# Graph convolution with batch normalisation and a top-2 expert feed-forward layer

A Trainium2 kernel in raw Bass, and a series of changes to it. Each change is traced through the code, then its result is given.

The kernel aggregates neighbour rows with one-hot matmuls over sorted edge windows, or 125 edges at a time in a general fallback arm taken when `verdict` is not zero. It then applies a two-layer transform with batch statistics, adds the input, normalises rows, and routes each row to two of eight experts. Routed rows are sorted into 128-row tiles, and 57 tiles pass through two expert matmul stages with high and low half-precision parts. SyncE loads tiles, TensorE transposes and multiplies, ScalarE applies Gelu, VectorE splits and scales, and GpSimd splits weights and scatters results. Buffers and PSUM banks alternate by tile, and counting semaphores order every hand-over.

## The inputs

The reference program's inputs, by name, type and shape:

~~~text
x: float32 [3125, 256]
src: int32 [53125]
dst: int32 [53125]
L0_gnn_W1: float32 [256, 512]
L0_gnn_b1: float32 [512]
L0_gnn_g1: float32 [512]
L0_gnn_bt1: float32 [512]
L0_gnn_W2: float32 [512, 256]
L0_gnn_b2: float32 [256]
L0_gnn_g2: float32 [256]
L0_gnn_bt2: float32 [256]
L0_gnn_eps_gin: float32 []
L0_ffn_Wr: float32 [256, 8]
L0_ffn_br: float32 [8]
L0_ffn_ln_g: float32 [8, 256]
L0_ffn_ln_b: float32 [8, 256]
L0_ffn_W1: float32 [8, 256, 1024]
L0_ffn_b1: float32 [8, 1024]
L0_ffn_W2: float32 [8, 1024, 256]
L0_ffn_b2: float32 [8, 256]
~~~

## The kernel

This version passes the check below. Parts that the changes do not touch are left out, as marked.

~~~python
from contextlib import ExitStack
import numpy as np
import concourse.bass as bass
from concourse import mybir
F32 = mybir.dt.float32
F16 = mybir.dt.float16
I32 = mybir.dt.int32
U32 = mybir.dt.uint32
ALU = mybir.AluOpType
ACT = mybir.ActivationFunctionType
AX = mybir.AxisListType
N, D, E = 3125, 256, 53125
P = 125
C = N // P
G, S = 5, 5
XG = 4
HID = 2 * D
X, H = 8, 1024
EPS = 1e-5
BW, BJ = 16, 8
NB = C * BJ
HB = NB // 2
U = 3
WIN = U * P
PITCH = 25
NWIN = (E - WIN) // PITCH + 1
EROW = E // P
SEG = EROW // PITCH
KEY = BW * C
WSCALE = 64.0
MAGIC = 12582912.0
PIECES = [(500 * i, min(500, N - 500 * i)) for i in range(7)]
T = 128
CAP = -(-(N + T) // T) * T
NT = -(-2 * N // T) + X
TAB = NT + 3
SPARE = TAB - (-(-2 * N // T))
ROW = D + 1
# ... lines 39 to 41 left out
NV = V_GB1 + 18
PARTS = 4 * X
EARLY, AFTER_SUM, AFTER_CONV = 8, 10, 20
def width(j):
    return min(BW, P - BW * j)
class Steps:
    def __init__(self, sem):
        self.sem, self.n = sem, 0
    def inc(self, ins):
        ins.then_inc(self.sem, 1)
        self.n += 1
        return self.n
def build(nc, x, src, dst, gW1, gb1, gg1, gbt1, gW2, gb2, gg2, gbt2, eps_gin, Wr, br, ln_g, ln_b,
          W1, b1, W2, b2, out):
    ctx = ExitStack()
    with ctx:
        base = (nc.sbuf_base + 31) // 32 * 32
        top = nc.sbuf_usable_end - 128
        ctx.enter_context(nc.sbuf_tensor("arena", [128, top - base], mybir.dt.uint8))
        at = {"now": base}
        def place(name, shape, dt, offset=None):
            size = int(np.prod(shape[1:])) * mybir.dt.size(dt)
            if offset is None:
                offset = at["now"]
                at["now"] = offset + (size + 31) // 32 * 32
            assert offset + size <= top, (name, offset + size - top)
            return nc.alloc_sbuf_tensor_at(name, shape, dt, offset=offset)
        def sem(name):
            return ctx.enter_context(nc.semaphore(name))
        bank = [ctx.enter_context(nc.psum_tensor(f"bank{i}", [128, 512], F32)) for i in range(8)]
# ... lines 72 to 133 left out
        wait_src = place("wait_src", [1, 8], F32)
        after_wait = place("after_wait", [1, 8], F32)
        pad_row = place("pad_row", [128, ROW], F32)
        b2_all = place("b2_all", [128, X, D], F32)
# ... lines 138 to 140 left out
        WSZ = 4 * 2048 * 2
# ... lines 142 to 202 left out
        window_rows = nc.dram_tensor("window_rows", [NWIN, 2 * WIN], I32).ap()
        h_table = nc.dram_tensor("h_table", [N, D], F32).ap()
        sorted_rows = nc.dram_tensor("sorted_rows", [X * CAP + SPARE * T, ROW], F32).ap()
        results = nc.dram_tensor("results", [2 * N + T, D], F32).ap()
# ... lines 207 to 271 left out
        pads_out = sem("pads_sent")
        counted = sem("experts_counted")
        ends_summed = sem("ends_summed")
        tiles_ready = sem("tile_steps_ready")
        tiles_summed = sem("tile_steps_summed")
        table_ready = sem("tile_table_ready")
        mix_exp = sem("mix_exponentials_ready")
        stage_in = [sem(f"stage_in{i}") for i in range(3)]
        waited = sem("gpsimd_waited")
        fb_waited = sem("general_gpsimd_waited")
        w_scaled = sem("weight_scaled")
        hi_made = sem("weight_hi_made")
        weights_ready = sem("weights_ready")
        xs_in = [sem(f"xs_in{i}") for i in range(4)]
        xs_turned = sem("xs_turned")
        xe_ready = sem("xe_ready")
        xhi_ready = sem("xe_hi_ready")
        xp_ready = sem("xe_parts_ready")
        hid_summed = sem("hidden_summed")
        act_ready = sem("gelu_ready")
        ahi_ready = sem("gelu_hi_ready")
        ap_ready = sem("gelu_parts_ready")
        y_summed = sem("results_summed")
        ys_ready = sem("results_ready")
        scattered = sem("results_scattered")
# ... lines 297 to 299 left out
        block = ctx.enter_context(nc.Block())
        def load_rows(eng, to, of, done):
            eng.dma_start(to[0:112], of[0:112]).then_inc(done, 16)
            eng.dma_start(to[112:P], of[112:P]).then_inc(done, 16)
        def part_of(q):
            e, k = divmod(q, 4)
            if k < 2:
                return W1[e, 128 * k:128 * k + 128, :]
            return W2[e, 512 * (k - 2):512 * (k - 1), :].rearrange("(b p) d -> p b d", p=128)
        def stage_of(q):
            s = stage[q % 3][:, :]
            return s if q % 4 < 2 else s.rearrange("p (b d) -> p b d", d=D)
        def w_at(q, lo):
            e, k = divmod(q, 4)
            o = e * 8192 + (k // 2 * 2 + lo) * 2048 + k % 2 * 1024
            return wts[:, o:o + 1024]
        @block.sync
        def _(sp):
# ... lines 318 to 336 left out
            def load_part(q):
                if q >= 3:
                    sp.wait_ge(weights_ready, q - 2)
                sp.dma_start(stage_of(q), part_of(q)).then_inc(stage_in[q % 3], 16)
            for q in range(3):
# ... lines 342 to 354 left out
            for k in range(SPARE):
                r = X * CAP + T * k
                sp.dma_start(sorted_rows[r:r + T, :], pad_row[:, :]).then_inc(pads_out, 16)
            sp.wait_ge(zT_ready, C)
            sp.dma_start(gW2_sb[:, :, :], gW2.rearrange("(k p) n -> p k n", p=128)).then_inc(gW2_in, 16)
            def load_again(g):
                o = S * (g % XG)
                load_rows(sp, xagain[:, o:o + S, :], x_t[:, S * g:S * g + S, :], xagain_in)
# ... lines 363 to 369 left out
            for e in range(X):
                r = sp.value_load(pad_at[0:1, e:e + 1], min_val=0, max_val=X * CAP - T)
                sp.dma_start(sorted_rows[bass.ds(r, T), :], pad_row[:, :]).then_inc(pads_out, 16)
            sp.wait_ge(rows_out, 16 * 2 * C)
            sp.wait_ge(pads_out, 16 * (X + SPARE))
            def load_tile(i, b):
                r = sp.value_load(tile_row[0:1, bass.ds(i, 1)], min_val=0, max_val=X * CAP + (SPARE - 1) * T)
                sp.dma_start(xs[b][:, :], sorted_rows[bass.ds(r, T), :]).then_inc(xs_in[b], 16)
            for i in range(4):
                load_tile(i, i)
# ... lines 380 to 384 left out
            with sp.Fori(0, (NT - 1 - 12) // 4) as it:
                for k in range(4):
                    i = it * 4 + (12 + k)
                    sp.wait_ge(scattered, i * 16 + 16)
                    load_tile(i + 4, k)
            sp.wait_ge(scattered, 16 * NT)
            for k in range(4):
                sp.wait_ge(xs_in[k], 16 * (TAB // 4))
# ... lines 393 to 402 left out
        def _(pool):
            g = nc.gpsimd
            g.memset(wait_src[:, :], 0.0).then_inc(made, 1)
            g.memset(ident[:, :], 0.0).then_inc(made, 1)
            g.memset(ones16[:, :], 1.0).then_inc(made, 1)
            g.memset(ones[:, :], 1.0).then_inc(made, 1)
            g.memset(before16[:, :], 1.0).then_inc(made, 1)
            g.memset(upto[:, :], 1.0).then_inc(made, 1)
            g.iota(node0[:, :], pattern=[[P, C + 1], [BW, BJ]], base=0, channel_multiplier=0,
                   allow_small_or_imprecise_dtypes=True).then_inc(made, 1)
            g.iota(key_iota[:, :], pattern=[[1, KEY]], base=0, channel_multiplier=0,
                   allow_small_or_imprecise_dtypes=True).then_inc(made, 1)
            pool.wait_ge(made, 8)
            g.affine_select(out=ident[:, :], in_=ident[:, :], compare_op=ALU.not_equal, fill=1.0, base=0,
                            pattern=[[-1, 128]], channel_multiplier=1).then_inc(turned_made, 1)
            for n, edges in enumerate((dst, src)):
                cols = window_rows[:, n * WIN:(n + 1) * WIN]
                for r0, r1 in ((0, NWIN // 16 * 16), (NWIN // 16 * 16, NWIN)):
# ... lines 421 to 434 left out
            g.memset(pad_row[:, :], 0.0).then_inc(pads_ready, 1)
            pool.wait_ge(pads_ready, 1)
            g.iota(pad_row[:, D:ROW].bitcast(I32), pattern=[[1, 1]], base=2 * N, channel_multiplier=1)\
                .then_inc(pads_ready, 1)
            pool.wait_ge(windows_out, 64)
            pool.wait_ge(starts_ready, 1)
            for i in range(2):
                g.indirect_dma_start(out=win[i][:, :], out_offset=None, in_=window_rows,
                                     in_offset=bass.IndirectOffsetOnAxis(ap=starti[:, i:i + 1], axis=0))\
                    .then_inc(win_in[i], 16)
            def carry_wait(done, n):
                pool.wait_ge(done, n)
                g.tensor_tensor(after_wait[:, :], wait_src[:, :], wait_src[:, :], ALU.add).then_inc(done, 1)
            pool.wait_ge(flag_ready, 1)
            verdict = pool.value_load(flag[0:1, 0:1], min_val=0, max_val=1 << 20)
            with pool.If(verdict == 0):
                pool.nop()
            with pool.Else():
                pool.wait_ge(fb_in, 48)
                with pool.Fori(0, EROW) as t:
                    pool.wait_ge(fb_index_ready, t + 1)
                    carry_wait(fb_waited, t)
                    g.indirect_dma_start(out=gathered[:, :], out_offset=None, in_=h_table,
                                         in_offset=bass.IndirectOffsetOnAxis(ap=fb_index[:, 0:1], axis=0))\
                        .then_inc(fb_gathered, 16)
            def split(q):
                s = stage[q % 3]
                pool.wait_ge(stage_in[q % 3], 16 * (q // 3 + 1))
                g.tensor_scalar(s[:, :], s[:, :], WSCALE, 1.0, ALU.mult, ALU.mult).then_inc(w_scaled, 1)
                pool.wait_ge(w_scaled, q + 1)
                g.tensor_scalar(w_at(q, 0), s[:, :], 1.0, 1.0, ALU.mult, ALU.mult).then_inc(hi_made, 1)
                pool.wait_ge(hi_made, q + 1)
                g.tensor_tensor(w_at(q, 1), s[:, :], w_at(q, 0), ALU.subtract).then_inc(weights_ready, 1)
            for q in range(EARLY):
                split(q)
            pool.wait_ge(zT_ready, C)
            for q in range(EARLY, AFTER_SUM):
                split(q)
            pool.wait_ge(c_summed, 14)
            for q in range(AFTER_SUM, AFTER_CONV):
                split(q)
            for c in range(C):
                s = c % S
                if s == 0:
                    pool.wait_ge(rows_ready, c // S + 1)
                for k in range(2):
                    g.indirect_dma_start(out=sorted_rows, out_offset=bass.IndirectOffsetOnAxis(
                        ap=sloti[:, k, s:s + 1], axis=0), in_=rows[:, s, k, :], in_offset=None)\
                        .then_inc(rows_out, 16)
            def scatter(i, b, r):
                pool.wait_ge(ys_ready, i + 1)
                carry_wait(waited, i)
                g.indirect_dma_start(out=results, out_offset=bass.IndirectOffsetOnAxis(
                    ap=xs[r][:, D:ROW].bitcast(I32), axis=0), in_=ys[b][:, :], in_offset=None)\
                    .then_inc(scattered, 16)
            pool.wait_ge(rows_out, 16 * 2 * C)
            for i in range(13):
                if i + AFTER_CONV < PARTS:
                    split(i + AFTER_CONV)
                if i:
                    pool.wait_ge(scattered, 16 * i)
                scatter(i, i % 2, i % 4)
            with pool.Fori(0, (NT - 13) // 4) as it:
                for k in range(4):
                    i = it * 4 + (13 + k)
                    pool.wait_ge(scattered, i * 16)
                    scatter(i, (13 + k) % 2, (13 + k) % 4)
        @block.vector
        def _(v):
            d = nc.vector
            vs = Steps(vec)
            def ordered():
                v.wait_ge(vec, vs.n)
            v.wait_ge(dst_in, 48)
            vs.inc(d.memset(bad[:, :], 0.0))
            vs.inc(d.tensor_copy(dstf[:, :], dst_nat[:, :]))
            ordered()
            vs.inc(d.tensor_tensor(over[:, 0:EROW - 1], dstf[:, 0:EROW - 1], dstf[:, 1:EROW], ALU.is_gt))
            vs.inc(d.tensor_tensor(bad[0:P - 1, 1:2], dstf[0:P - 1, EROW - 1:EROW], next_dst[0:P - 1, :],
                                   ALU.is_gt))
            ordered()
            v.wait_ge(made, 8)
            vs.inc(d.tensor_reduce(bad[:, 0:1], over[:, 0:EROW - 1], AX.X, ALU.add))
            seg = dstf[:, :].rearrange("p (k s) -> p k s", s=PITCH)
            first_node = node0[:, 0:NB].unsqueeze(1).to_broadcast([P, SEG, NB])
            next_node = node0[:, 1:NB + 1].unsqueeze(1).to_broadcast([P, SEG, NB])
            vs.inc(d.tensor_tensor(last_cmp[:, :, :], first_node,
                                   seg[:, :, PITCH - 1:PITCH].to_broadcast([P, SEG, NB]), ALU.is_gt))
            d.tensor_tensor(first_cmp[:, :, :], next_node, seg[:, :, 0:1].to_broadcast([P, SEG, NB]),
                            ALU.is_gt).then_inc(cmp_ready, 1)
            v.wait_ge(starts_summed, 1)
# ... lines 526 to 534 left out
            def parts(n):
                sl = slice(S * n, S * n + S)
                v.wait_ge(h_ready, S * n + S)
                vs.inc(d.tensor_copy(h16[:, sl, 0:D], h32[:, sl, :]))
                ordered()
                d.tensor_tensor(h16[:, sl, D:2 * D], h32[:, sl, :], h16[:, sl, 0:D], ALU.subtract)\
                    .then_inc(parts_ready, 1)
# ... lines 542 to 561 left out
            def window_keys(i):
                v.wait_ge(win_in[i], 16)
                dcol, scol = win[i][:, 0:WIN], win[i][:, WIN:2 * WIN]
                vs.inc(d.tensor_scalar(wq[i][:, :], scol, -(P - 1) / 2.0, 1.0 / P, ALU.add, ALU.mult))
                vs.inc(d.tensor_scalar(wkey[i][:, :], dcol, cnt[:, 4 + i:5 + i], float(C), ALU.subtract, ALU.mult))
                ordered()
                vs.inc(d.tensor_scalar(wq[i][:, :], wq[i][:, :], MAGIC, MAGIC, ALU.add, ALU.subtract))
                ordered()
                vs.inc(d.scalar_tensor_tensor(out=wlow[i][:, :], in0=wq[i][:, :], scalar=-float(P), in1=scol,
                                              op0=ALU.mult, op1=ALU.add))
                d.tensor_tensor(wkey[i][:, :], wkey[i][:, :], wq[i][:, :], ALU.add).then_inc(keys_made, 1)
            norm_group(0)
            window_keys(0)
# ... lines 575 to 590 left out
            def chunk(c, b):
                static = isinstance(c, int)
                if not static or c >= 2:
                    v.wait_ge(onehots_ready, c * BJ - BJ)
                d.tensor_copy(kc[b][:, 0, :, :], keys[:, bass.ds(c * BJ, BJ), :]).then_inc(kc_ready, 1)
                d.tensor_copy(kc[b][:, 1, :, :], lows[:, bass.ds(c * BJ, BJ), :]).then_inc(kc_ready, 1)
                v.wait_ge(kc_ready, c * 2 + 2)
                for j in range(BJ):
# ... lines 599 to 609 left out
            def z(c, b):
                v.wait_ge(sums_ready, c + 1)
                if not isinstance(c, int) or c >= 2:
                    v.wait_ge(z_turned, c - 1)
                d.scalar_tensor_tensor(out=zs[b][:, :], in0=h32[:, bass.ds(c, 1), :].rearrange("p a d -> p (a d)"),
                                       scalar=eps1[:, 0:1], in1=bank[b][0:P, 0:D], op0=ALU.mult,
                                       op1=ALU.add).then_inc(z_ready, 1)
            v.wait_ge(flag_ready, 1)
            verdict = v.value_load(flag[0:1, 0:1], min_val=0, max_val=1 << 20)
            with v.If(verdict == 0):
                ordered()
# ... lines 621 to 627 left out
                z(C - 1, 0)
            with v.Else():
                ordered()
                v.wait_ge(fb_in, 64)
                v.wait_ge(parts_ready, G)
                d.memset(agg[:, :, :], 0.0).then_inc(fb_zero, 1)
                v.wait_ge(fb_zero, 1)
                with v.Fori(0, EROW) as t:
                    d.tensor_copy(fb_index[:, :], src_nat[:, bass.ds(t, 1)]).then_inc(fb_index_ready, 1)
                    v.wait_ge(fb_gathered, t * 16 + 16)
                    d.tensor_copy(fb_dst[:, :], dstf[:, bass.ds(t, 1)]).then_inc(fb_zero, 1)
                    with v.Fori(0, C) as c:
                        v.wait_ge(fb_zero, t + 2)
                        d.tensor_tensor(fb_rel[:, :], fb_dst[:, :], node0[:, bass.ds(c * BJ, 1)], ALU.subtract)\
                            .then_inc(fb_rel_ready, 1)
                        v.wait_ge(fb_rel_ready, t * C + c + 1)
                        d.tensor_scalar(fb_hot[:, :], key_iota[:, 0:P], fb_rel[:, 0:1], None, ALU.is_equal)\
                            .then_inc(fb_hot_ready, 1)
                        v.wait_ge(fb_summed, t * C + c + 1)
                        a = agg[:, bass.ds(c, 1), :].rearrange("p a d -> p (a d)")
                        d.tensor_tensor(a, bank[1][0:P, 0:D], a, ALU.add).then_inc(fb_added, 1)
                        v.wait_ge(fb_added, t * C + c + 1)
                with v.Fori(0, C) as c:
                    a = agg[:, bass.ds(c, 1), :].rearrange("p a d -> p (a d)")
                    hc = h32[:, bass.ds(c, 1), :].rearrange("p a d -> p (a d)")
                    v.wait_ge(fb_turned, c)
                    d.scalar_tensor_tensor(out=zs[0][:, :], in0=hc, scalar=eps1[:, 0:1], in1=a,
                                           op0=ALU.mult, op1=ALU.add).then_inc(fb_z, 1)
            def batch_scales(m, bn, bt, gcol, btcol):
                one = slice(m, m + 1)
                ordered()
                vs.inc(d.bn_aggr(bn_mv[:, m, :], bn))
                ordered()
                d.tensor_scalar_add(bn_var[:, one], bn_mv[:, m, 1:2], EPS).then_inc(bn_var_ready, 1)
                v.wait_ge(bn_std_ready, m + 1)
                vs.inc(d.reciprocal(bn_r[:, one], bn_std[:, one]))
                ordered()
                vs.inc(d.tensor_tensor(bn_scale[:, one], bn_r[:, one], vcols[:, gcol:gcol + 1], ALU.mult))
                ordered()
                vs.inc(d.tensor_tensor(bn_ms[:, one], bn_mv[:, m, 0:1], bn_scale[:, one], ALU.mult))
                ordered()
                d.tensor_tensor(bn_shift[:, one], vcols[:, btcol:btcol + 1], bn_ms[:, one], ALU.subtract)\
                    .then_inc(bn_ready, 1)
            for m in range(4):
                for i, (c0, n) in enumerate(PIECES):
                    v.wait_ge(t_ready, 7 * m + i + 1)
                    vs.inc(d.bn_stats(bn1[:, m, i, :], tT[:, m, c0:c0 + n]))
                batch_scales(m, bn1[:, m, :, :].rearrange("p a b -> p (a b)"), None, V_GG1 + m, V_GBT1 + m)
            for i, (c0, n) in enumerate(PIECES):
                for f in range(2):
                    v.wait_ge(c_ready, 2 * i + f + 1)
# ... lines 679 to 681 left out
            def add_x(n):
                for s in range(S):
                    c = S * n + s
                    v.wait_ge(u_turned, c + 1)
                    d.tensor_tensor(x2[:, c, :], bank[3 + c % 2][0:P, 0:D],
                                    xagain[:, c % (XG * S), :], ALU.add)\
                        .then_inc(x2_ready, 1)
            def row_stats(n, which, of, ready):
                first = vs.n
                for s in range(S):
                    ready(s)
                    vs.inc(d.bn_stats(stats[which][:, s, :], of(s)))
                for s in range(S):
                    v.wait_ge(vec, first + s + 1)
                    vs.inc(d.bn_aggr(mv[which][:, s, :], stats[which][:, s, :]))
                ordered()
                d.tensor_scalar_add(var_eps[which][:, :], mv[which][:, :, 1], EPS).then_inc(var2_ready, 1)
            def row_scales(n, which):
                v.wait_ge(std2_ready, 2 * n + which + 1)
                vs.inc(d.reciprocal(rstd[which][:, :], std[which][:, :]))
                ordered()
                d.scalar_tensor_tensor(out=shift[which][:, :], in0=mv[which][:, :, 0], scalar=-1.0,
                                       in1=rstd[which][:, :], op0=ALU.mult, op1=ALU.mult).then_inc(norm2_ready, 1)
# ... lines 705 to 707 left out
            for n in range(G):
# ... lines 709 to 732 left out
                ordered()
                d.tensor_tensor(both[:, :, :], hot[:, 0, :, :], hot[:, 1, :, :], ALU.add).then_inc(both_ready, 1)
                v.wait_ge(both_ready, n + 1)
                vs.inc(d.tensor_reduce(group_sum[:, :], both[:, :, :].rearrange("p s e -> p e s"), AX.X, ALU.add))
# ... lines 737 to 773 left out
            d.scalar_tensor_tensor(out=tile_row[:, :], in0=tile_no[0:1, :], scalar=float(T),
                                   in1=bank[2][0:1, 32:32 + TAB], op0=ALU.mult, op1=ALU.add).then_inc(table_ready, 1)
            d.tensor_scalar_min(tile_expert[:, :], bank[2][0:1, 128:128 + TAB], float(X - 1)).then_inc(table_ready, 1)
            v.wait_ge(mix_exp, 1)
            vs.inc(d.tensor_scalar_add(gap_sum[:, :], gap_exp[:, :], 1.0))
# ... lines 779 to 783 left out
            def tile_input(i, b):
                e = v.value_load(tile_expert[0:1, bass.ds(i, 1)], min_val=0, max_val=X - 1)
                v.wait_ge(xs_turned, i + 1)
                if not isinstance(i, int) or i >= 2:
                    v.wait_ge(xp_ready, i - 1)
                for k in range(2):
                    ins = d.tensor_scalar(xe[b][:, k, :], bank[6 + b][:, T * k:T * k + T],
                                          vcols[:, bass.ds(e * 2 + (V_LNG + k), 1)],
                                          vcols[:, bass.ds(e * 2 + (V_LNB + k), 1)], ALU.mult, ALU.add)
                ins.then_inc(xe_ready, 1)
                v.wait_ge(xe_ready, i + 1)
                if not isinstance(i, int) or i >= 2:
                    v.wait_ge(hid_summed, i * 2 - 2)
                d.tensor_copy(xp[b][:, 0, :, :], xe[b][:, :, :]).then_inc(xhi_ready, 1)
                v.wait_ge(xhi_ready, i + 1)
                d.tensor_tensor(xp[b][:, 1, :, :], xe[b][:, :, :], xp[b][:, 0, :, :], ALU.subtract)\
                    .then_inc(xp_ready, 1)
            def tile_act(i, b, h):
                hb = slice(4 * h, 4 * h + 4)
                v.wait_ge(act_ready, i * 2 + (h + 1))
                if not isinstance(i, int) or i >= 2:
                    v.wait_ge(y_summed, i - 1)
                d.tensor_copy(ap_[b][:, 0, hb, :], act[:, hb, :]).then_inc(ahi_ready, 1)
                v.wait_ge(ahi_ready, i * 2 + (h + 1))
                d.tensor_tensor(ap_[b][:, 1, hb, :], act[:, hb, :], ap_[b][:, 0, hb, :], ALU.subtract)\
                    .then_inc(ap_ready, 1)
            def tile_result(i, b):
                e = v.value_load(tile_expert[0:1, bass.ds(i, 1)], min_val=0, max_val=X - 1)
                v.wait_ge(y_summed, i + 1)
                if not isinstance(i, int) or i >= 2:
                    v.wait_ge(scattered, i * 16 - 16)
                d.scalar_tensor_tensor(out=ys[b][:, :], in0=bank[4 + b][:, 0:D], scalar=1.0 / WSCALE,
                                       in1=b2_all[:, bass.ds(e, 1), :].rearrange("p a d -> p (a d)"),
                                       op0=ALU.mult, op1=ALU.add).then_inc(ys_ready, 1)
            tile_input(0, 0)
            tile_input(1, 1)
            tile_act(0, 0, 0)
            tile_act(0, 0, 1)
            def tile_step(i, b):
                tile_act(i + 1, 1 - b, 0)
                tile_input(i + 2, b)
                tile_act(i + 1, 1 - b, 1)
                tile_result(i, b)
            tile_step(0, 0)
            tile_step(1, 1)
            with v.Fori(0, (NT - 3) // 2) as it:
                for k in range(2):
                    tile_step(it * 2 + (2 + k), k)
            tile_result(NT - 1, 0)
            for g in range(G):
                v.wait_ge(res_in[g], 64)
                for k in range(2):
                    for s in range(S):
# ... lines 837 to 839 left out
                        d.scalar_tensor_tensor(out=x2[:, c, :], in0=res[:, k, c, :], scalar=mix[:, k, c:c + 1],
                                               in1=x2[:, c, :], op0=ALU.mult, op1=ALU.add).then_inc(mixed, 1)
        @block.scalar
        def _(a):
# ... lines 844 to 853 left out
            def chunk(c, b):
                static = isinstance(c, int)
                for j in range(BJ):
                    a.wait_ge(block_summed, c * BJ + (j + 1))
                    if j == 0 and (not static or c >= 2):
                        a.wait_ge(sums_ready, c - 1)
                    n = width(j)
                    s_.activation(counts[b][:, :, BW * j:BW * j + n],
                                  bank[5 + j % 2][0:P, 0:C * n].rearrange("p (n h) -> p h n", h=C),
                                  ACT.Copy).then_inc(counts_ready, 1)
                    if j == 7 and (not static or c >= 2):
                        store_zT(c - 2)
            def store_zT(c):
                a.wait_ge(z_turned, c + 1)
                s_.activation(zT[:, :, bass.ds(c * P, P)], bank[2][:, 0:2 * P].rearrange("p (k n) -> p k n", k=2),
                              ACT.Copy).then_inc(zT_ready, 1)
            a.wait_ge(flag_ready, 1)
            verdict = a.value_load(flag[0:1, 0:1], min_val=0, max_val=1 << 20)
# ... lines 872 to 879 left out
            with a.Else():
                with a.Fori(0, C) as c:
                    a.wait_ge(fb_turned, c + 1)
                    s_.activation(zT[:, :, bass.ds(c * P, P)],
                                  bank[2][:, 0:2 * P].rearrange("p (k n) -> p k n", k=2),
                                  ACT.Copy).then_inc(zT_ready, 1)
            def deviation(m):
                a.wait_ge(bn_var_ready, m + 1)
                s_.activation(bn_std[:, m:m + 1], bn_var[:, m:m + 1], ACT.Sqrt).then_inc(bn_std_ready, 1)
# ... lines 889 to 902 left out
            def store_c(i):
                c0, n = PIECES[i]
                for f in range(2):
                    r = 2 * i + f
                    a.wait_ge(c_summed, r + 1)
                    s_.activation(cT[:, f, c0:c0 + n], bank[(0, 1, 2, 7)[r % 4]][:, 0:n], ACT.Identity,
                                  bias=vcols[:, V_GB2 + f:V_GB2 + f + 1]).then_inc(c_ready, 1)
# ... lines 910 to 918 left out
            def relu_tile(c):
                b = c % 2
                if c >= 2:
                    a.wait_ge(u_turned, c - 1)
                for f in range(2):
                    ins = s_.activation(uS[b][:, f, :], cT[:, f, P * c:P * c + P], ACT.Relu,
                                        scale=bn_scale[:, 4 + f:5 + f], bias=bn_shift[:, 4 + f:5 + f])
                ins.then_inc(u_ready, 1)
# ... lines 927 to 952 left out
            def gelu(i, b):
                e = a.value_load(tile_expert[0:1, bass.ds(i, 1)], min_val=0, max_val=X - 1)
                for h in range(2):
                    a.wait_ge(hid_summed, i * 2 + (h + 1))
                    if not isinstance(i, int) or i >= 1:
                        a.wait_ge(ap_ready, i * 2 - 2 + (h + 1))
                    for q in range(4 * h, 4 * h + 4):
                        ins = s_.activation(act[:, q, :], bank[2 * b + h][:, T * (q % 4):T * (q % 4) + T],
                                            ACT.Gelu, scale=1.0 / WSCALE,
                                            bias=vcols[:, bass.ds(e * 8 + (V_B1 + q), 1)])
                    ins.then_inc(act_ready, 1)
            gelu(0, 0)
            with a.Fori(0, (NT - 1) // 4) as it:
                for k in range(4):
                    gelu(it * 4 + (k + 1), (k + 1) % 2)
        @block.tensor
        def _(pe):
            t = nc.tensor
            pe.wait_ge(made, 8)
            pe.wait_ge(turned_made, 1)
            pe.wait_ge(cmp_ready, 1)
            for i in range(2):
                hb = slice(HB * i, HB * i + HB)
                for col, of in ((i, last_cmp), (2 + i, first_cmp)):
                    for k in range(SEG):
                        t.matmul(bank[0][0:HB, col:col + 1], of[:, k, hb], ones16[0:P, 0:1],
                                 start=(k == 0), stop=(k == SEG - 1))
                last = t.matmul(bank[0][0:HB, 4 + i:5 + i], node0[0:1, hb], ones[0:1, 0:1], start=True, stop=True)
# ... lines 981 to 992 left out
            flags = ((bad[:, 0:1], P), (bad[:, 1:2], P), (missed[:, 0:1], HB), (missed[:, 1:2], HB))
            for n, (of, k) in enumerate(flags):
                last = t.matmul(bank[0][0:1, 8:9], of, ones[0:k, 0:1], start=(n == 0), stop=(n == 3))
            last.then_inc(flag_summed, 1)
            SHARE = [0, 3, 3, 4, 4, 4, 4, 3]
            def dense(c, b, k0, k1):
                for k in range(k0, k1):
                    for part in range(2):
                        last = t.matmul(bank[b][0:P, 0:D], counts[b][:, k, :], h16[:, k, D * part:D * part + D],
                                        start=(k == 0 and part == 0), stop=(k == C - 1 and part == 1))
                if k1 == C:
                    last.then_inc(sums_ready, 1)
            def turn_z(c, b):
                pe.wait_ge(z_ready, c + 1)
                if not isinstance(c, int) or c >= 1:
                    pe.wait_ge(zT_ready, c)
                for k in range(2):
                    last = t.transpose(bank[2][:, P * k:P * k + P], zs[b][:, 128 * k:128 * k + 128], ident[0:P, 0:P])
                last.then_inc(z_turned, 1)
# ... lines 1012 to 1033 left out
            pe.wait_ge(flag_ready, 1)
            verdict = pe.value_load(flag[0:1, 0:1], min_val=0, max_val=1 << 20)
            with pe.If(verdict == 0):
                pe.wait_ge(parts_ready, G)
# ... lines 1038 to 1047 left out
            with pe.Else():
# ... lines 1049 to 1051 left out
                        t.matmul(bank[1][0:P, 0:D], fb_hot[:, :], gathered[:, :], start=True, stop=True)\
                            .then_inc(fb_summed, 1)
                with pe.Fori(0, C) as c:
                    pe.wait_ge(fb_z, c + 1)
                    pe.wait_ge(zT_ready, c)
                    for k in range(2):
                        last = t.transpose(bank[2][:, P * k:P * k + P], zs[0][:, 128 * k:128 * k + 128],
                                           ident[0:P, 0:P])
                    last.then_inc(fb_turned, 1)
            pe.wait_ge(zT_ready, C)
            pe.wait_ge(late_in, 64)
            for m in range(4):
                for i, (c0, n) in enumerate(PIECES):
                    q = 7 * m + i
                    if q >= 4:
                        pe.wait_ge(t_ready, q - 3)
                    for k in range(2):
                        last = t.matmul(bank[3 + q % 4][:, 0:n], gW1_sb[:, k, 128 * m:128 * m + 128],
                                        zT[:, k, c0:c0 + n], start=(k == 0), stop=(k == 1))
                    last.then_inc(t_summed, 1)
            pe.wait_ge(gW2_in, 16)
            for i, (c0, n) in enumerate(PIECES):
                pe.wait_ge(t_normed, 3 + i + 1)
                for f in range(2):
# ... lines 1076 to 1086 left out
            def turn_u(c):
                b = c % 2
                pe.wait_ge(u_ready, c + 1)
                if c >= 2:
                    pe.wait_ge(x2_ready, c - 1)
                for k in range(2):
                    last = t.transpose(bank[3 + b][0:P, 128 * k:128 * k + 128], uS[b][:, k, :], ident[:, :])
                last.then_inc(u_turned, 1)
# ... lines 1095 to 1100 left out
                def turn_y(s):
                    c = S * n + s
                    pe.wait_ge(y_ready, c + 1)
                    if c >= 2:
                        pe.wait_ge(yT_ready, c - 1)
                    for k in range(2):
                        last = t.transpose(bank[5 + c % 2][:, P * k:P * k + P], y[:, s, 128 * k:128 * k + 128],
                                           ident[0:P, 0:P])
                    last.then_inc(y_turned, 1)
# ... lines 1110 to 1140 left out
                last = t.matmul(bank[2][0:1, 32 + 96 * k:32 + 96 * k + TAB], ones[0:X, 0:1], passed[:, k, :],
                                start=True, stop=True)
            last.then_inc(tiles_summed, 1)
            pe.wait_ge(table_ready, 3)
            def turn_rows(r, b, laps):
                pe.wait_ge(xs_in[r], laps * 16 + 16)
                for k in range(2):
                    last = t.transpose(bank[6 + b][:, T * k:T * k + T], xs[r][:, 128 * k:128 * k + 128], ident[:, :])
                last.then_inc(xs_turned, 1)
            def hidden(i, b):
                e = pe.value_load(tile_expert[0:1, bass.ds(i, 1)], min_val=0, max_val=X - 1)
                pe.wait_ge(weights_ready, e * 4 + 4)
                pe.wait_ge(xp_ready, i + 1)
                for h in range(2):
                    if not isinstance(i, int) or i >= 2:
                        pe.wait_ge(act_ready, i * 2 - 4 + (h + 1))
                    for q in range(4 * h, 4 * h + 4):
                        terms = [(wlo, xlo, k) for wlo, xlo in ((0, 0), (0, 1), (1, 0)) for k in range(2)]
                        for n, (wlo, xlo, k) in enumerate(terms):
                            last = t.matmul(bank[2 * b + h][:, T * (q % 4):T * (q % 4) + T],
                                            wts[:, bass.ds(e * 8192 + (wlo * 2048 + k * 1024 + 128 * q), 128)],
                                            xp[b][:, xlo, k, :], start=(n == 0), stop=(n == 5))
                    last.then_inc(hid_summed, 1)
            def result(i, b):
                e = pe.value_load(tile_expert[0:1, bass.ds(i, 1)], min_val=0, max_val=X - 1)
                if not isinstance(i, int) or i >= 2:
                    pe.wait_ge(ys_ready, i - 1)
                for h in range(2):
                    pe.wait_ge(ap_ready, i * 2 + (h + 1))
                    for q in range(4 * h, 4 * h + 4):
                        for n, (alo, wlo) in enumerate(((0, 0), (1, 0), (0, 1))):
                            last = t.matmul(bank[4 + b][:, 0:D], ap_[b][:, alo, q, :],
                                            wts[:, bass.ds(e * 8192 + ((2 + wlo) * 2048 + D * q), D)],
                                            start=(q == 0 and n == 0), stop=(q == 7 and n == 2))
                last.then_inc(y_summed, 1)
            turn_rows(0, 0, 0)
            turn_rows(1, 1, 0)
            hidden(0, 0)
            def tile_step(i, k, laps):
                hidden(i + 1, (k + 1) % 2)
                pe.wait_ge(xe_ready, i + 1)
                turn_rows((k + 2) % 4, k % 2, laps + (k + 2) // 4)
                result(i, k % 2)
            for k in range(4):
                tile_step(k, k, 0)
            with pe.Fori(0, (NT - 1) // 4 - 1) as it:
                for k in range(4):
                    tile_step(it * 4 + (4 + k), k, it + 1)
            result(NT - 1, 0)
_INS = ['x', 'src', 'dst', 'L0_gnn_W1', 'L0_gnn_b1', 'L0_gnn_g1', 'L0_gnn_bt1', 'L0_gnn_W2', 'L0_gnn_b2',
        'L0_gnn_g2', 'L0_gnn_bt2', 'L0_gnn_eps_gin', 'L0_ffn_Wr', 'L0_ffn_br', 'L0_ffn_ln_g', 'L0_ffn_ln_b',
        'L0_ffn_W1', 'L0_ffn_b1', 'L0_ffn_W2', 'L0_ffn_b2']
def kernel(**inputs):
    import numpy as _np
    import concourse.bacc as _bacc
    from concourse import mybir as _mybir
    from concourse.bass_utils import run_bass_kernel_spmd as _run
    nc = _bacc.Bacc("TRN2", target_bir_lowering=False, num_devices=1)
    arrays, args = {}, []
    for name in _INS:
# ... lines 1201 to 1204 left out
        args.append(nc.dram_tensor(f"in_{name}_dram", a.shape, _mybir.dt.from_np(a.dtype), kind="ExternalInput").ap())
    args.append(nc.dram_tensor("out_0_dram", (N, D), _mybir.dt.float32, kind="ExternalOutput").ap())
    build(nc, *args)
    r = _run(nc, [arrays], core_ids=[0])
    return r.results[0]["out_0_dram"]
~~~

## The check

Each version is built for the chip and then run in the instruction-level simulator with its race detector on. The run must end, and the outputs must be finite and agree with the reference within bounds. A version can fail by a data race (a PSUM bank conflict among them), a semaphore race, a deadlock, NaN or inf, wrong values, a read of memory that it has not written, or a refusal by the build. The simulator fills memory that was never written with NaN and refuses most reads of bytes that still belong to an earlier tile.

## Change 1, to the kernel above

~~~diff
--- before.py
+++ after.py
@@ -483,7 +483,7 @@
                         .then_inc(rows_out, 16)
             def scatter(i, b, r):
                 pool.wait_ge(ys_ready, i + 1)
-                carry_wait(waited, i)
+                g.memset(after_wait[:, :], 0.0).then_inc(waited, 1)
                 g.indirect_dma_start(out=results, out_offset=bass.IndirectOffsetOnAxis(
                     ap=xs[r][:, D:ROW].bitcast(I32), axis=0), in_=ys[b][:, :], in_offset=None)\
                     .then_inc(scattered, 16)
@@ -513,7 +513,7 @@
             vs.inc(d.tensor_tensor(bad[0:P - 1, 1:2], dstf[0:P - 1, EROW - 1:EROW], next_dst[0:P - 1, :],
                                    ALU.is_gt))
             ordered()
-            v.wait_ge(made, 8)
+            v.wait_ge(made, 7)
             vs.inc(d.tensor_reduce(bad[:, 0:1], over[:, 0:EROW - 1], AX.X, ALU.add))
             seg = dstf[:, :].rearrange("p (k s) -> p k s", s=PITCH)
             first_node = node0[:, 0:NB].unsqueeze(1).to_broadcast([P, SEG, NB])
~~~

In `scatter`, the call `carry_wait(waited, i)` becomes a `g.memset` of `after_wait` that increments `waited` with no wait on it, and the vector engine's `made` threshold falls from 8 to 7. Two things are to be checked: whether each write of `after_wait` is ordered after the previous one, and whether `node0` and `key_iota` are complete before every vector read of them.

Every `scatter` issues `g.memset(after_wait[:, :], 0.0)`, and no line waits on `waited`. For `i` from 1 to 11, `split(i + AFTER_CONV)` runs first. Its `pool.wait_ge(w_scaled, q + 1)` is met by a Pool instruction queued behind the previous memset, so that memset has ended.

At `i = 12` the test `i + AFTER_CONV < PARTS` is 32 < 32, and no split runs. Between memsets 11 and 12 the only waits are on `scattered` at 192, raised by a DMA, and `ys_ready` at 13, raised by VectorE. The last awaited Pool completion is `hi_made` at 32, two instructions before memset 11. The two writes are unordered. On a chip one core owns partition 0 and both writes store zero, so no value would be harmed.

`node0` is the seventh of eight `made` increments, `key_iota` the eighth. The Trainium skill, "GPSIMD Engine Reference", has each core finish its share before starting the next instruction, so seven cover `node0`. The printed `key_iota` read follows `window_keys(0)`, whose gather was issued after `pool.wait_ge(made, 8)`. Only `after_wait` breaks.

Verdict: it fails with a data race.

Result: the version failed with a data race.

~~~text
RaceCondition: Single-core race (core 0)
WRITE(after_wait_118) without proper synchronization with prior op WRITE(after_wait_118) which is Pool instruction #197, but this WRITE is only synchronized with Pool instructions through #195.
Prior Instruction I-1307 :  PL Memset wait:S[results_ready]>=12 out=[dt.float32@after_wait_118_set:[[8, 1], [1, 8]]] mode=Const constant=0  update:S[gpsimd_waited]++1
Current Instruction I-1313 :  PL Memset wait:S[results_ready]>=13 out=[dt.float32@after_wait_118_set:[[8, 1], [1, 8]]] mode=Const constant=0  update:S[gpsimd_waited]++1
~~~

## Change 2, to the kernel above

~~~diff
--- before.py
+++ after.py
@@ -792,8 +792,6 @@
                                           vcols[:, bass.ds(e * 2 + (V_LNB + k), 1)], ALU.mult, ALU.add)
                 ins.then_inc(xe_ready, 1)
                 v.wait_ge(xe_ready, i + 1)
-                if not isinstance(i, int) or i >= 2:
-                    v.wait_ge(hid_summed, i * 2 - 2)
                 d.tensor_copy(xp[b][:, 0, :, :], xe[b][:, :, :]).then_inc(xhi_ready, 1)
                 v.wait_ge(xhi_ready, i + 1)
                 d.tensor_tensor(xp[b][:, 1, :, :], xe[b][:, :, :], xp[b][:, 0, :, :], ALU.subtract)\
@@ -801,8 +799,6 @@
             def tile_act(i, b, h):
                 hb = slice(4 * h, 4 * h + 4)
                 v.wait_ge(act_ready, i * 2 + (h + 1))
-                if not isinstance(i, int) or i >= 2:
-                    v.wait_ge(y_summed, i - 1)
                 d.tensor_copy(ap_[b][:, 0, hb, :], act[:, hb, :]).then_inc(ahi_ready, 1)
                 v.wait_ge(ahi_ready, i * 2 + (h + 1))
                 d.tensor_tensor(ap_[b][:, 1, hb, :], act[:, hb, :], ap_[b][:, 0, hb, :], ALU.subtract)\
~~~

The vector engine no longer waits on `hid_summed` before it refills `xp[b]` in `tile_input`, nor on `y_summed` before it refills `ap_[b]` in `tile_act`. Two things are to be checked: whether the remaining waits order the `hidden` reads of `xp[b]` for tile `i - 2` before its refill, and whether they order the `result` reads of `ap_[b]` for that tile before its refill.

`hidden(i - 2)` reads `xp[b]`, and `tile_input(i, b)` refills it after `v.wait_ge(xs_turned, i + 1)`. `turn_rows` raises `xs_turned` once per tile: tiles 0 and 1 ahead of the steps, then tile `j + 2` inside `tile_step(j)`. Count `i + 1` therefore comes from `tile_step(i - 2)`, which issues `hidden(i - 1)` before it turns rows, and `hidden(i - 2)` was issued before that. The Trainium skill, "TensorE: Matmul & The Clock Gate", says that matmuls start and complete in program order. The reads of `xp[b]` have ended when the wait passes.

`result(i - 2)` reads `ap_[b]`, and `tile_act` refills half `h` after `act_ready` reaches 2i + h + 1. `gelu` raises that count only after `a.wait_ge(hid_summed, i * 2 + (h + 1))`. `hid_summed` rises twice per tile, so 2i + 1 comes from the first half of `hidden(i)`, which opens `tile_step(i - 1)`. `result(i - 2)` closes `tile_step(i - 2)`, so its 24 matmuls complete earlier. For tile 2, count 5 follows `result(0)`. Both refills are ordered by the waits that remain.

Verdict: it passes the check.

Result: the version passed the check.

## Change 3, to the kernel above

~~~diff
--- before.py
+++ after.py
@@ -278,7 +278,6 @@
         mix_exp = sem("mix_exponentials_ready")
         stage_in = [sem(f"stage_in{i}") for i in range(3)]
         waited = sem("gpsimd_waited")
-        fb_waited = sem("general_gpsimd_waited")
         w_scaled = sem("weight_scaled")
         hi_made = sem("weight_hi_made")
         weights_ready = sem("weights_ready")
@@ -442,9 +441,8 @@
                 g.indirect_dma_start(out=win[i][:, :], out_offset=None, in_=window_rows,
                                      in_offset=bass.IndirectOffsetOnAxis(ap=starti[:, i:i + 1], axis=0))\
                     .then_inc(win_in[i], 16)
-            def carry_wait(done, n):
-                pool.wait_ge(done, n)
-                g.tensor_tensor(after_wait[:, :], wait_src[:, :], wait_src[:, :], ALU.add).then_inc(done, 1)
+            def carry_wait():
+                g.tensor_tensor(after_wait[:, :], wait_src[:, :], wait_src[:, :], ALU.add).then_inc(waited, 1)
             pool.wait_ge(flag_ready, 1)
             verdict = pool.value_load(flag[0:1, 0:1], min_val=0, max_val=1 << 20)
             with pool.If(verdict == 0):
@@ -453,7 +451,7 @@
                 pool.wait_ge(fb_in, 48)
                 with pool.Fori(0, EROW) as t:
                     pool.wait_ge(fb_index_ready, t + 1)
-                    carry_wait(fb_waited, t)
+                    carry_wait()
                     g.indirect_dma_start(out=gathered[:, :], out_offset=None, in_=h_table,
                                          in_offset=bass.IndirectOffsetOnAxis(ap=fb_index[:, 0:1], axis=0))\
                         .then_inc(fb_gathered, 16)
@@ -483,7 +481,7 @@
                         .then_inc(rows_out, 16)
             def scatter(i, b, r):
                 pool.wait_ge(ys_ready, i + 1)
-                carry_wait(waited, i)
+                carry_wait()
                 g.indirect_dma_start(out=results, out_offset=bass.IndirectOffsetOnAxis(
                     ap=xs[r][:, D:ROW].bitcast(I32), axis=0), in_=ys[b][:, :], in_offset=None)\
                     .then_inc(scattered, 16)
~~~

`carry_wait` loses its wait and its arguments, `fb_waited` is removed, and both callers now increment `waited`. Two things are to be checked: whether each write of `after_wait` in the `EROW` loop is ordered after the write of the previous pass, and whether each write of `after_wait` in `scatter` is ordered after the write before it.

The `EROW` loop stands under `pool.Else()` and writes `after_wait` in each of 425 passes. Its wait, `pool.wait_ge(fb_index_ready, t + 1)`, is raised by VectorE, whose printed waits in a pass count the gather, the TensorE sums and its own work. None shows that the previous Pool add ended, so these writes are unordered wherever that arm runs. With `verdict == 0` Pool executes only `pool.nop()` there and never meets this fault, while `scatter` runs for either verdict.

In `scatter`, nothing waits on `waited`. For `i` from 1 to 11, `split(i + AFTER_CONV)` comes first, and its `w_scaled` wait is met by a Pool instruction behind the previous add, which has therefore ended. At `i = 12`, 12 + 20 equals `PARTS` and no split runs. The only waits between adds 11 and 12 are on `scattered` at 192, a DMA count, and `ys_ready` at 13, a VectorE count. The last awaited Pool completion, `hi_made` at 32, precedes add 11. The writes race, although on a chip one core handles partition 0 in order and both store the same zero sum.

Verdict: it fails with a data race.

Result: the version failed with a data race.

~~~text
RaceCondition: Single-core race (core 0)
WRITE(after_wait_118) without proper synchronization with prior op WRITE(after_wait_118) which is Pool instruction #197, but this WRITE is only synchronized with Pool instructions through #195.
Prior Instruction I-1306 :  PL TensorTensor wait:S[results_ready]>=12 out=[dt.float32@after_wait_118_set:[[8, 1], [1, 8]]] in=[dt.float32@wait_src_117_set:[[8, 1], [1, 8]], dt.float32@wait_src_117_set:[[8, 1], [1, 8]]] op=AluOpType.add  update:S[gpsimd_waited]++1
Current Instruction I-1312 :  PL TensorTensor wait:S[results_ready]>=13 out=[dt.float32@after_wait_118_set:[[8, 1], [1, 8]]] in=[dt.float32@wait_src_117_set:[[8, 1], [1, 8]], dt.float32@wait_src_117_set:[[8, 1], [1, 8]]] op=AluOpType.add  update:S[gpsimd_waited]++1
~~~

## Change 4, to the kernel above

~~~diff
--- before.py
+++ after.py
@@ -483,7 +483,7 @@
                         .then_inc(rows_out, 16)
             def scatter(i, b, r):
                 pool.wait_ge(ys_ready, i + 1)
-                carry_wait(waited, i)
+                pool.nop()
                 g.indirect_dma_start(out=results, out_offset=bass.IndirectOffsetOnAxis(
                     ap=xs[r][:, D:ROW].bitcast(I32), axis=0), in_=ys[b][:, :], in_offset=None)\
                     .then_inc(scattered, 16)
@@ -513,7 +513,7 @@
             vs.inc(d.tensor_tensor(bad[0:P - 1, 1:2], dstf[0:P - 1, EROW - 1:EROW], next_dst[0:P - 1, :],
                                    ALU.is_gt))
             ordered()
-            v.wait_ge(made, 8)
+            v.wait_ge(made, 7)
             vs.inc(d.tensor_reduce(bad[:, 0:1], over[:, 0:EROW - 1], AX.X, ALU.add))
             seg = dstf[:, :].rearrange("p (k s) -> p k s", s=PITCH)
             first_node = node0[:, 0:NB].unsqueeze(1).to_broadcast([P, SEG, NB])
~~~

In `scatter`, `pool.nop()` takes the place of `carry_wait(waited, i)`, and the vector engine's first wait on `made` asks for 7 instead of 8. Two things are to be checked: whether the indirect DMA's read of `ys[b]` is ordered after the `ys_ready` wait, and whether `node0` and `key_iota` are complete before every vector read of them.

Pool's stream in `scatter` holds `pool.wait_ge(ys_ready, i + 1)`, then `pool.nop()`, then the indirect DMA. DMA engines wait on no semaphore: the issuing sequencer waits before it dispatches, and a nop is a sequencer instruction too. `tile_result` raises `ys_ready` once per tile when its write of `ys[b]` completes, so count `i + 1` covers tile `i`. The index column in `xs[r]` is covered as well, since the sums behind `ys_ready` follow the `turn_rows` that waited on `xs_in[r]`. In `scatter`, `waited` loses its wait and its increment together, so nothing is left waiting on it.

`made` rises eight times, with `node0` written by the seventh instruction and `key_iota` by the eighth. Each Pool core finishes its share of one instruction before it starts the next, so completions come in order and seven increments include `node0`. The printed VectorE read `key_iota[:, 0:P]` comes after `window_keys(0)`. That function waits for `win_in`, raised by a gather that Pool issues after its own `pool.wait_ge(made, 8)`. Both constants are complete at their printed reads.

Verdict: it passes the check.

Result: the version passed the check.

## Change 5, to the kernel above

~~~diff
--- before.py
+++ after.py
@@ -1058,6 +1058,7 @@
                         last = t.transpose(bank[2][:, P * k:P * k + P], zs[0][:, 128 * k:128 * k + 128],
                                            ident[0:P, 0:P])
                     last.then_inc(fb_turned, 1)
+                    pe.wait_ge(zT_ready, c + 1)
             pe.wait_ge(zT_ready, C)
             pe.wait_ge(late_in, 64)
             for m in range(4):
@@ -1147,46 +1148,64 @@
                 for k in range(2):
                     last = t.transpose(bank[6 + b][:, T * k:T * k + T], xs[r][:, 128 * k:128 * k + 128], ident[:, :])
                 last.then_inc(xs_turned, 1)
-            def hidden(i, b):
-                e = pe.value_load(tile_expert[0:1, bass.ds(i, 1)], min_val=0, max_val=X - 1)
-                pe.wait_ge(weights_ready, e * 4 + 4)
-                pe.wait_ge(xp_ready, i + 1)
-                for h in range(2):
-                    if not isinstance(i, int) or i >= 2:
-                        pe.wait_ge(act_ready, i * 2 - 4 + (h + 1))
-                    for q in range(4 * h, 4 * h + 4):
-                        terms = [(wlo, xlo, k) for wlo, xlo in ((0, 0), (0, 1), (1, 0)) for k in range(2)]
-                        for n, (wlo, xlo, k) in enumerate(terms):
-                            last = t.matmul(bank[2 * b + h][:, T * (q % 4):T * (q % 4) + T],
-                                            wts[:, bass.ds(e * 8192 + (wlo * 2048 + k * 1024 + 128 * q), 128)],
-                                            xp[b][:, xlo, k, :], start=(n == 0), stop=(n == 5))
-                    last.then_inc(hid_summed, 1)
-            def result(i, b):
-                e = pe.value_load(tile_expert[0:1, bass.ds(i, 1)], min_val=0, max_val=X - 1)
-                if not isinstance(i, int) or i >= 2:
+            W_AT = 8192
+            def hidden_terms(e, b, h):
+                for q in range(4 * h, 4 * h + 4):
+                    terms = [(wlo, xlo, k) for wlo, xlo in ((0, 0), (0, 1), (1, 0)) for k in range(2)]
+                    for n, (wlo, xlo, k) in enumerate(terms):
+                        yield t.matmul(bank[2 * b + h][:, T * (q % 4):T * (q % 4) + T],
+                                       wts[:, bass.ds(e * W_AT + (wlo * 2048 + k * 1024 + 128 * q), 128)],
+                                       xp[b][:, xlo, k, :], start=(n == 0), stop=(n == 5))
+            def result_terms(e, b, h):
+                for q in range(4 * h, 4 * h + 4):
+                    for n, (alo, wlo) in enumerate(((0, 0), (1, 0), (0, 1))):
+                        yield t.matmul(bank[4 + b][:, 0:D], ap_[b][:, alo, q, :],
+                                       wts[:, bass.ds(e * W_AT + ((2 + wlo) * 2048 + D * q), D)],
+                                       start=(q == 0 and n == 0), stop=(q == 7 and n == 2))
+            def experts_of(i, n):
+                return nc.values_load_multi_w_load_instructions(
+                    tile_expert[0:1, bass.ds(i, n)], engines=[mybir.EngineType.PE], min_val=0, max_val=X - 1)[1]
+            def tile_step(i, k, laps, e, e1):
+                b, b1 = k % 2, (k + 1) % 2
+                static = isinstance(i, int)
+                pe.wait_ge(xe_ready, i + 1)
+                turn_rows((k + 2) % 4, b, laps + (k + 2) // 4)
+                pe.wait_ge(weights_ready, e1 * 4 + 4)
+                pe.wait_ge(xp_ready, i + 2)
+                if not static or i >= 2:
                     pe.wait_ge(ys_ready, i - 1)
                 for h in range(2):
+                    if not static or i >= 1:
+                        pe.wait_ge(act_ready, i * 2 - 2 + (h + 1))
                     pe.wait_ge(ap_ready, i * 2 + (h + 1))
-                    for q in range(4 * h, 4 * h + 4):
-                        for n, (alo, wlo) in enumerate(((0, 0), (1, 0), (0, 1))):
-                            last = t.matmul(bank[4 + b][:, 0:D], ap_[b][:, alo, q, :],
-                                            wts[:, bass.ds(e * 8192 + ((2 + wlo) * 2048 + D * q), D)],
-                                            start=(q == 0 and n == 0), stop=(q == 7 and n == 2))
-                last.then_inc(y_summed, 1)
+                    hid, res_ = hidden_terms(e1, b1, h), result_terms(e, b, h)
+                    for _ in range(12):
+                        next(hid)
+                        last = next(hid)
+                        last_result = next(res_)
+                    last.then_inc(hid_summed, 1)
+                last_result.then_inc(y_summed, 1)
             turn_rows(0, 0, 0)
             turn_rows(1, 1, 0)
-            hidden(0, 0)
-            def tile_step(i, k, laps):
-                hidden(i + 1, (k + 1) % 2)
-                pe.wait_ge(xe_ready, i + 1)
-                turn_rows((k + 2) % 4, k % 2, laps + (k + 2) // 4)
-                result(i, k % 2)
+            e = experts_of(0, 5)
+            pe.wait_ge(weights_ready, e[0] * 4 + 4)
+            pe.wait_ge(xp_ready, 1)
+            for h in range(2):
+                for last in hidden_terms(e[0], 0, h):
+                    pass
+                last.then_inc(hid_summed, 1)
             for k in range(4):
-                tile_step(k, k, 0)
+                tile_step(k, k, 0, e[k], e[k + 1])
             with pe.Fori(0, (NT - 1) // 4 - 1) as it:
+                e = experts_of(it * 4 + 4, 5)
                 for k in range(4):
-                    tile_step(it * 4 + (4 + k), k, it + 1)
-            result(NT - 1, 0)
+                    tile_step(it * 4 + (4 + k), k, it + 1, e[k], e[k + 1])
+            e = experts_of(NT - 1, 1)
+            for h in range(2):
+                pe.wait_ge(ap_ready, (NT - 1) * 2 + h + 1)
+                for last in result_terms(e[0], 0, h):
+                    pass
+            last.then_inc(y_summed, 1)
 _INS = ['x', 'src', 'dst', 'L0_gnn_W1', 'L0_gnn_b1', 'L0_gnn_g1', 'L0_gnn_bt1', 'L0_gnn_W2', 'L0_gnn_b2',
         'L0_gnn_g2', 'L0_gnn_bt2', 'L0_gnn_eps_gin', 'L0_ffn_Wr', 'L0_ffn_br', 'L0_ffn_ln_g', 'L0_ffn_ln_b',
         'L0_ffn_W1', 'L0_ffn_b1', 'L0_ffn_W2', 'L0_ffn_b2']
~~~

The tensor engine now turns rows first in each `tile_step`, alternates the `hidden_terms` and `result_terms` matmuls, loads expert numbers five at a time until the last tile, and waits on `zT_ready` after each pair of fallback transposes. Two things are to be checked: whether the `xp_ready`, `act_ready` and `ap_ready` waits can be met without matmuls queued behind them, and whether the interleaved groups keep their partial sums in `bank`.

In `tile_step(i)`, `xp_ready` at i + 2 needs `tile_input(i + 1)`, hence `xs_turned` at i + 2 from step i - 1 and `hid_summed` at 2i from step i - 2. For i above 0, VectorE runs it after `tile_act` of tile i, half 0, whose `gelu` needs `hid_summed` at 2i + 1. `ap_ready` at 2i + 2 needs `hid_summed` at 2i + 2. Step i - 1 raises both; the code ahead of the steps turns tiles 0 and 1 and sums tile 0. `act_ready` concerns tile i - 1. The added `zT_ready` wait needs only the `fb_turned` increment just above it.

Hidden sums use banks 0 to 3, results bank 4 or 5, turned rows bank 6 or 7. By the Trainium skill, "PSUM — Partial Sum Buffer", a starting matmul clears bits only in its own bank, so no hidden start disturbs the 24-matmul result. Inside a hidden bank each 128-column group ends its six matmuls before the next start, and data stays. The last result has no `ys_ready` wait, but `ap_ready` at 113 follows `tile_result` of tile 54 in VectorE's FIFO, so `bank[4]` has been read.

Verdict: it passes the check.

Result: the version passed the check.

## Change 6, to the kernel above

~~~diff
--- before.py
+++ after.py
@@ -634,10 +634,10 @@
                 v.wait_ge(fb_zero, 1)
                 with v.Fori(0, EROW) as t:
                     d.tensor_copy(fb_index[:, :], src_nat[:, bass.ds(t, 1)]).then_inc(fb_index_ready, 1)
+                    d.tensor_copy(fb_dst[:, :], dstf[:, bass.ds(t, 1)]).then_inc(fb_zero, 1)
+                    v.wait_ge(fb_zero, t + 2)
                     v.wait_ge(fb_gathered, t * 16 + 16)
-                    d.tensor_copy(fb_dst[:, :], dstf[:, bass.ds(t, 1)]).then_inc(fb_zero, 1)
                     with v.Fori(0, C) as c:
-                        v.wait_ge(fb_zero, t + 2)
                         d.tensor_tensor(fb_rel[:, :], fb_dst[:, :], node0[:, bass.ds(c * BJ, 1)], ALU.subtract)\
                             .then_inc(fb_rel_ready, 1)
                         v.wait_ge(fb_rel_ready, t * C + c + 1)
@@ -968,7 +968,7 @@
         @block.tensor
         def _(pe):
             t = nc.tensor
-            pe.wait_ge(made, 8)
+            pe.wait_ge(made, 7)
             pe.wait_ge(turned_made, 1)
             pe.wait_ge(cmp_ready, 1)
             for i in range(2):
~~~

In the fallback loop, the copy into `fb_dst` and one `fb_zero` wait move ahead of the `fb_gathered` wait, and the tensor engine's `made` threshold falls from 8 to 7. Two things are to be checked: whether every read of `fb_dst` falls between its own copy and the next, and whether each constant the tensor engine reads is complete when its opening waits pass.

`fb_dst` is written by the second `tensor_copy` of pass `t` and read by that pass's 25 subtractions, all on VectorE. `fb_zero` is 1 after the memset of `agg` and gains 1 per copy, so it reaches t + 2 when the copy of pass `t` completes. The single `v.wait_ge(fb_zero, t + 2)` stands ahead of the `C` loop and covers all 25 reads. Each subtraction is awaited through `fb_rel_ready`, and the pass ends with `fb_added` at 25t + 25, so the next copy meets no outstanding read. `fb_index_ready` is raised ahead of both waits, so Pool can issue the gather that `fb_gathered` counts.

`made` rises eight times, from six memsets and two iotas. The tensor engine's next line is `pe.wait_ge(turned_made, 1)`. That semaphore is raised by `affine_select` on `ident`, which Pool holds behind its own `pool.wait_ge(made, 8)`. When the opening waits have passed, all eight of those writes are complete and `ident` has its diagonal. `node0`, `ones` and `ones16` are therefore whole at their first matmul.

Verdict: it passes the check.

Result: the version passed the check.

## Change 7, to the kernel above

~~~diff
--- before.py
+++ after.py
@@ -650,9 +650,9 @@
                 with v.Fori(0, C) as c:
                     a = agg[:, bass.ds(c, 1), :].rearrange("p a d -> p (a d)")
                     hc = h32[:, bass.ds(c, 1), :].rearrange("p a d -> p (a d)")
-                    v.wait_ge(fb_turned, c)
                     d.scalar_tensor_tensor(out=zs[0][:, :], in0=hc, scalar=eps1[:, 0:1], in1=a,
                                            op0=ALU.mult, op1=ALU.add).then_inc(fb_z, 1)
+                    v.wait_ge(fb_turned, c + 1)
             def batch_scales(m, bn, bt, gcol, btcol):
                 one = slice(m, m + 1)
                 ordered()
~~~

In the vector engine's fallback loop over `C`, the wait on `fb_turned` moves from before the write of `zs[0]` to after it, and its threshold becomes `c + 1`. Two things are to be checked: whether each write of `zs[0]` is ordered after the transposes that read the previous contents, and whether `fb_turned` can reach `c + 1` while the vector engine is held at that wait.

Pass `c` writes `zs[0]` once, raising `fb_z`, and then holds at `v.wait_ge(fb_turned, c + 1)`. The tensor engine reads `zs[0]` in two transposes per pass and raises `fb_turned` on the second. A transpose is a matmul, and matmuls complete in program order, so count `c + 1` covers both reads. VectorE cannot leave pass `c` earlier, so the write of pass `c + 1` comes after them. Pass 0 follows no earlier write in this arm. After the last pass the count is 25, with every read ended.

While VectorE is held, `pe.wait_ge(fb_z, c + 1)` is met by the write already issued. The other wait of that pass is `pe.wait_ge(zT_ready, c)`. ScalarE's fallback loop raises `zT_ready` once per pass, after `a.wait_ge(fb_turned, c + 1)`, so its count `c` needs only `fb_turned` at `c`, reached in pass `c - 1`. For `c = 0` the threshold is 0. No step of this chain waits on a VectorE instruction behind the hold, so `fb_turned` reaches `c + 1` in each of the 25 passes.

Verdict: it passes the check.

Result: the version passed the check.
